# A change to a kernel

A Trainium2 kernel in Tile. Each change is traced through the code before it is run; then its result is given, and at the end why.

## The inputs

From the reference program:

~~~python
kernel_name = 'mk_adj_resnorm_d1_adj_256_054488'
def setup_inputs(seed: int = 0):
    np.random.seed(seed)
    _w = jnp.asarray
    def _rec_inputs():
        import jax
        import jax.numpy as jnp
        _gk = jax.random.key(seed)
        x = -7.109e-05 + 0.9999 * jax.random.normal(jax.random.fold_in(_gk, 1), (8, 2048, 256), jnp.float32)
        _a = jax.random.bernoulli(jax.random.fold_in(_gk, 2), 0.00390625, (2048, 2048))
        _a = jnp.logical_or(_a, jnp.swapaxes(_a, -1, -2))
        _a = jnp.logical_or(_a, jnp.eye(2048, dtype=bool))
        adj = _a.astype(jnp.int32)
        return x, adj
    x, adj = _rec_inputs()
    def _L0_gnn_setup():
        import jax, jax.numpy as jnp
        import numpy as np
        EPS = 1e-05
        def _layernorm(x, g, b):
            mu = jnp.mean(x, axis=-1, keepdims=True)
            var = jnp.mean(jnp.square(x - mu), axis=-1, keepdims=True)
            return (x - mu) * jax.lax.rsqrt(var + EPS) * g + b
        key = jax.random.key(seed)
        ks = jax.random.split(key, 8)
        F, N, C, H = (4096, 64, 256, 8)
        x = jax.random.normal(ks[0], (F, N, C), dtype=jnp.float32)
        adj = jax.random.randint(ks[1], (N, N), 0, 2, dtype=jnp.int32)
        adj = jnp.maximum(adj, jnp.eye(N, dtype=jnp.int32))
        s = 1.0 / np.sqrt(C)
        w_qkv = jax.random.normal(ks[2], (C, 3 * C), dtype=jnp.float32) * s
        w1 = jax.random.normal(ks[3], (C, C), dtype=jnp.float32) * s
        b1 = jnp.zeros((C,), dtype=jnp.float32)
        w2 = jax.random.normal(ks[4], (C, C), dtype=jnp.float32) * s
        b2 = jnp.zeros((C,), dtype=jnp.float32)
        ln1_g = jnp.ones((C,), jnp.float32)
        ln1_b = jnp.zeros((C,), jnp.float32)
        ln2_g = jnp.ones((C,), jnp.float32)
        ln2_b = jnp.zeros((C,), jnp.float32)
        return {'x': x, 'adj': adj, 'w_qkv': w_qkv, 'ln1_g': ln1_g, 'ln1_b': ln1_b, 'ln2_g': ln2_g, 'ln2_b': ln2_b, 'w1': w1, 'b1': b1, 'w2': w2, 'b2': b2}
    _L0_gnn_all = _L0_gnn_setup()
    _L0_gnn_in = {k: v for k, v in _L0_gnn_all.items() if k in ('w_qkv', 'ln1_g', 'ln1_b', 'ln2_g', 'ln2_b', 'w1', 'b1', 'w2', 'b2', )}
    del _L0_gnn_all
    return {
        "x": x,
        "adj": adj,
        "L0_gnn_w_qkv": _L0_gnn_in["w_qkv"],
        "L0_gnn_ln1_g": _L0_gnn_in["ln1_g"],
        "L0_gnn_ln1_b": _L0_gnn_in["ln1_b"],
        "L0_gnn_ln2_g": _L0_gnn_in["ln2_g"],
        "L0_gnn_ln2_b": _L0_gnn_in["ln2_b"],
        "L0_gnn_w1": _L0_gnn_in["w1"],
        "L0_gnn_b1": _L0_gnn_in["b1"],
        "L0_gnn_w2": _L0_gnn_in["w2"],
        "L0_gnn_b2": _L0_gnn_in["b2"],
    }
~~~

## The kernel

This version passes the check below.

~~~python
import math
from collections import deque
from contextlib import ExitStack
import concourse.bass as bass
import concourse.tile as tile
from concourse import mybir
from concourse._compat import with_exitstack
from concourse.masks import make_identity
F32 = mybir.dt.float32
BF16 = mybir.dt.bfloat16
I32 = mybir.dt.int32
F8 = mybir.dt.float8e5
AF = mybir.ActivationFunctionType
ALU = mybir.AluOpType
AX = mybir.AxisListType
P = 128
H = 8
D = 32
CH = 512
EPS = 1e-5
SUM_MIN = 1e-25
SUM_MAX = 1e19
BANK, TURNED, ROOM = -1, -2, -3
MASKED = -57344.0
BIG = 2.0 ** 64
LOWEST = -3.0e38
def stats(nc, small, t, mhalf):
    st = small.tile([P, nc.vector.BN_STATS_DIM], F32, name="st")
    nc.vector.bn_stats(st, t)
    mv = small.tile([P, nc.vector.BN_AGGR_DIM], F32, name="mv")
    nc.vector.bn_aggr(mv, st)
    rs = small.tile([P, 1], F32, name="rs")
    nc.gpsimd.tensor_scalar(rs, mv[:, 1:2], EPS, 1.0, op0=ALU.add, op1=ALU.mult)
    nc.gpsimd.tensor_tensor(rs, rs, mhalf, ALU.pow)
    return mv, rs
def normalize(nc, dst, t, mv, rs):
    nc.vector.tensor_scalar(dst, t, mv[:, 0:1], rs, op0=ALU.subtract, op1=ALU.mult)
@with_exitstack
def fast_path(ctx, tc, cst, x, adj, out, RS):
    nc = tc.nc
    F, N, C = x.shape
    NCK, TPC, MB = N // CH, CH // P, N // P
    dp = ctx.enter_context(tc.tile_pool(name="dp", bufs=1, space=bass.MemoryType.DRAM))
    mkp = ctx.enter_context(tc.tile_pool(name="mkp", bufs=2))
    ld = ctx.enter_context(tc.tile_pool(name="ld", bufs=3))
    kp = ctx.enter_context(tc.tile_pool(name="kp", bufs=2 * NCK + 2))
    qp = ctx.enter_context(tc.tile_pool(name="qp", bufs=NCK + 1))
    vp = ctx.enter_context(tc.tile_pool(name="vp", bufs=2 * NCK + 2))
    pp = ctx.enter_context(tc.tile_pool(name="pp", bufs=10))
    work = ctx.enter_context(tc.tile_pool(name="work", bufs=1))
    yp = ctx.enter_context(tc.tile_pool(name="yp", bufs=2))
    op = ctx.enter_context(tc.tile_pool(name="op", bufs=1))
    small = ctx.enter_context(tc.tile_pool(name="small", bufs=4))
    ps_s = [ctx.enter_context(tc.tile_pool(name=f"ps_s{i}", bufs=1, space=bass.MemoryType.PSUM)) for i in range(3)]
    ps_x = [ctx.enter_context(tc.tile_pool(name=f"ps_x{i}", bufs=1, space=bass.MemoryType.PSUM)) for i in range(2)]
    ctx.enter_context(tc.manual_schedule())
    ident, identb, wqkv, w1s, w2s = cst["ident"], cst["identb"], cst["wqkv"], cst["w1s"], cst["w2s"]
    state = {"pair": 0, "side": None, "turn": 0, "turned": False, "tails": 0}
    def score_pair():
        i = state["pair"]
        state["pair"] = (i + 1) % 3
        return ps_s[i].tile([P, 2, CH], F32, name=f"s{i}")
    def bank(dt=F32):
        shape = [P, CH] if dt == F32 else [P, 2, CH]
        if state["side"] is not None:
            i = 1 - state["side"]
            return ps_x[i].tile(shape, dt, name=f"x{i}")
        i = state["turn"]
        state["turn"] = (i + 1) % 5
        pool = ps_s[i] if i < 3 else ps_x[i - 3]
        return pool.tile(shape, dt, name=f"s{i}" if i < 3 else f"x{i - 3}")
    MD = dp.tile([NCK, P, MB, CH], F8, name="md")
    MK = {}
    def turn_mask(qc, mc):
        if mc == 0:
            MK[0, qc] = mkp.tile([P, MB, CH], F8, name="mask")
        cv = ld.tile([P, TPC, CH], BF16, name="in")
        for half in range(2):
            t = ld.tile([P, 2, CH], I32, name="in")
            q0 = qc * CH + half * 2 * P
            nc.sync.dma_start(t, adj[q0:q0 + 2 * P, mc * CH:(mc + 1) * CH].rearrange("(j p) m -> p j m", p=P))
            nc.vector.tensor_scalar(cv[:, 2 * half:2 * half + 2, :], t, 0.0, MASKED, op0=ALU.is_le, op1=ALU.mult)
            yield 1
        yield 1
        for half in range(2):
            yield BANK
            ps = bank(BF16)
            for r in range(2):
                for j in range(TPC):
                    rr = 2 * half + r
                    nc.tensor.transpose(ps[:, r, j * P:(j + 1) * P], cv[:, j, rr * P:(rr + 1) * P], identb)
            nc.scalar.copy(MK[0, qc][:, mc * TPC + 2 * half:mc * TPC + 2 * half + 2, :], ps, saturate=False)
        if mc == NCK - 1:
            nc.sync.dma_start(MD[qc], MK[0, qc])
    def load_mask(f, qc):
        MK[f, qc] = mkp.tile([P, MB, CH], F8, name="mask")
        nc.sync.dma_start(MK[f, qc], MD[qc])
    QT, KT, V = {}, {}, {}
    def project(f, c):
        xc = ld.tile([P, TPC, C], F32, name="in")
        nc.sync.dma_start(xc, x[f, c * CH:(c + 1) * CH, :].rearrange("(j p) c -> p j c", p=P))
        yield 3
        yield TURNED
        state["turned"] = True
        xT = work.tile([P, 2, CH], F32, name="turned")
        for a in range(2):
            yield BANK
            ps = bank()
            for j in range(TPC):
                nc.tensor.transpose(ps[:, j * P:(j + 1) * P], xc[:, j, a * P:(a + 1) * P], ident)
            nc.scalar.copy(xT[:, a, :], ps)
        yield 1
        for store, pool, name, k0 in ((KT, kp, "kT", C), (QT, qp, "qT", 0)):
            if store is QT:
                QT[f, c] = pool.tile([P, 2, CH], F32, name=name)
            for g in range(2):
                if store is KT:
                    KT[f, c, g] = pool.tile([P, CH], F32, name=name)
                yield BANK
                ps = bank()
                for a in range(2):
                    nc.tensor.matmul(ps, wqkv[:, a, k0 + g * P:k0 + (g + 1) * P], xT[:, a, :],
                                     start=(a == 0), stop=(a == 1))
                nc.scalar.copy(KT[f, c, g] if store is KT else QT[f, c][:, g, :], ps)
        for g in range(2):
            yield BANK
            v = vp.tile([P, TPC, P], F32, name="v")
            ps = bank()
            for j in range(TPC):
                for a in range(2):
                    nc.tensor.matmul(ps[:, j * P:(j + 1) * P], xT[:, a, j * P:(j + 1) * P],
                                     wqkv[:, a, 2 * C + g * P:2 * C + (g + 1) * P], start=(a == 0), stop=(a == 1))
            nc.scalar.copy(v, ps.rearrange("p (j c) -> p j c", c=P))
            V[f, c, g] = v
        state["turned"] = False
    PT, O, OT, RC = {}, {}, {}, {}
    def scores(item):
        f, qc, g, mb = item
        pt = PT[item] = pp.tile([P, 4, CH], F32, name="p")
        ps2 = [score_pair() for _ in range(2)]
        for half in (1, 0):
            for j in range(2):
                r = D * (2 * half + j)
                nc.tensor.matmul(ps2[half][:, j, :], KT[f, mb // TPC, g][r:r + D, (mb % TPC) * P:(mb % TPC + 1) * P],
                                 QT[f, qc][r:r + D, g, :], start=True, stop=True)
        for half, ps in enumerate(ps2):
            nc.vector.tensor_tensor(pt[:, 2 * half:2 * half + 2, :], ps,
                                    MK[f, qc][:, mb, None, :].to_broadcast([P, 2, CH]), ALU.add)
        nc.scalar.activation(pt, pt, AF.Exp, scale=1.0 / math.sqrt(D))
    LAST = MB - 1
    def values(item):
        f, qc, g, mb = item
        grp = (f, qc, g)
        if mb == 0:
            i = state["side"]
            O[grp] = ps_x[i].tile([P, CH], F32, name=f"x{i}")
        for h in range(4):
            r = D * h
            nc.tensor.matmul(O[grp][r:r + D, :], V[f, mb // TPC, g][:, mb % TPC, r:r + D], PT[item][:, h, :],
                             start=(mb == 0), stop=(mb == LAST))
        if mb == LAST:
            OT[grp] = op.tile([P, CH], F32, name=f"oT{g}")
            nc.scalar.copy(OT[grp], O.pop(grp))
    POOLED = (0, 3, 6, 8, 11, 13, 15)
    MOVED = ((1, 4, 7, 10), (2, 5, 9, 12))
    ALONE = 14
    SUM = 4
    def add_up(item):
        f, qc, g, mb = item
        for chain in MOVED:
            if mb in chain[1:]:
                nc.gpsimd.dma_start(PT[f, qc, g, chain[0]], PT.pop(item), accum_op=ALU.add)
        if mb in POOLED[1:]:
            first = PT[f, qc, g, POOLED[0]]
            nc.gpsimd.tensor_tensor(first, first, PT.pop(item), ALU.add)
    def norm(t):
        mv = small.tile([P, TPC, nc.vector.BN_AGGR_DIM], F32, name="mv")
        for j in range(TPC):
            st = small.tile([P, nc.vector.BN_STATS_DIM], F32, name="st")
            nc.vector.bn_stats(st, t[:, j, :])
            nc.vector.bn_aggr(mv[:, j, :], st)
            yield 1
        rs = small.tile([P, TPC], F32, name="rs")
        nc.gpsimd.tensor_scalar(rs, mv[:, :, 1], EPS, 1.0, op0=ALU.add, op1=ALU.mult)
        nc.gpsimd.tensor_tensor(rs, rs, cst["mhalf"], ALU.pow)
        nb = small.tile([P, TPC], F32, name="nb")
        nc.gpsimd.tensor_tensor(nb, mv[:, :, 0], rs, ALU.mult)
        nc.gpsimd.tensor_scalar(nb, nb, -1.0, 1.0, op0=ALU.mult, op1=ALU.mult)
        yield 2
        for j in range(TPC):
            nc.scalar.activation(t[:, j, :], t[:, j, :], AF.Identity, bias=nb[:, j:j + 1], scale=rs[:, j:j + 1])
            yield 1
    def rows(v):
        return v[:, None, :].to_broadcast([P, TPC, C])
    def denominator(f, qc, g):
        grp = (f, qc, g)
        terms = [PT.pop((f, qc, g, ALONE))] + [PT.pop((f, qc, g, chain[0])) for chain in MOVED + (POOLED,)]
        yield BANK
        ps = bank()
        for n, term in enumerate(terms):
            if n == 2:
                yield BANK
            for h in range(4):
                r = D * h
                nc.tensor.matmul(ps[r:r + D, :], cst["ones"], term[:, h, :], start=(n == 0), stop=(n == 3))
        dT = op.tile([P, CH], F32, name="dT")
        nc.scalar.copy(dT, ps)
        yield 1
        yield BANK
        ps = bank()
        for j in range(TPC):
            nc.tensor.transpose(ps[:, j * P:(j + 1) * P], dT[:, j::TPC], ident)
        if g == 0:
            RC[f, qc] = op.tile([P, TPC, H], F32, name="rc")
        rc = RC[f, qc]
        den = ps.rearrange("p (j c) -> p j c", c=P)[:, :, ::D]
        nc.vector.reciprocal(rc[:, :, 4 * g:4 * g + 4], den)
        nc.vector.tensor_tensor(RS[:, 0], RS[:, 0], den, ALU.add)
        nc.vector.tensor_tensor(RS[:, 1], RS[:, 1], den, ALU.min)
        if g == 1:
            start(items.index((f, qc, g, LAST)) + SUM + 2, tail(f, qc), 1)
    def tail(f, qc):
        yield ROOM
        state["tails"] += 1
        rc = RC.pop((f, qc))
        xin = x[f, qc * CH:(qc + 1) * CH, :].rearrange("(p j) c -> p j c", p=P)
        y = yp.tile([P, TPC, C], F32, name="y")
        for gg in range(2):
            oT = OT.pop((f, qc, gg))
            yield BANK
            ps = bank()
            for j in range(TPC):
                nc.tensor.transpose(ps[:, j * P:(j + 1) * P], oT[:, j::TPC], ident)
            nc.vector.tensor_tensor(y[:, :, gg * P:(gg + 1) * P].rearrange("p j (h d) -> p j h d", d=D),
                                    ps.rearrange("p (j h d) -> p j h d", h=4, d=D),
                                    rc[:, :, 4 * gg:4 * gg + 4, None].to_broadcast([P, TPC, 4, D]), ALU.mult)
        yield 1
        nc.gpsimd.dma_start(y, xin, accum_op=ALU.add)
        yield 5
        yield from norm(y)
        yield TURNED
        state["turned"] = True
        yT = work.tile([P, 2, CH], F32, name="turned")
        for a in range(2):
            yield BANK
            ps = bank()
            for j in range(TPC):
                nc.tensor.transpose(ps[:, j * P:(j + 1) * P], y[:, j, a * P:(a + 1) * P], ident)
            nc.scalar.activation(yT[:, a, :], ps, AF.Identity, bias=cst["be1c"][:, a:a + 1], scale=cst["g1c"][:, a:a + 1])
        yield 1
        nc.gpsimd.tensor_tensor(y, y, rows(cst["g1r"]), ALU.mult)
        yield 1
        nc.gpsimd.tensor_tensor(y, y, rows(cst["be1b2r"]), ALU.add)
        hT = work.tile([P, 2, CH], F32, name="hT")
        for d in range(2):
            yield BANK
            ps = bank()
            for a in range(2):
                nc.tensor.matmul(ps, w1s[:, a, d * P:(d + 1) * P], yT[:, a, :], start=(a == 0), stop=(a == 1))
            nc.scalar.activation(hT[:, d, :], ps, AF.Relu, bias=cst["b1s"][:, d:d + 1], scale=1.0)
        state["turned"] = False
        yield 1
        z = y
        for jj in range(0, TPC, 2):
            yield BANK
            ps = bank()
            for j in range(jj, jj + 2):
                for d in range(2):
                    nc.tensor.matmul(ps[:, (j - jj) * C:(j - jj + 1) * C], hT[:, d, j * P:(j + 1) * P], w2s[:, d, :],
                                     start=(d == 0), stop=(d == 1))
            nc.vector.tensor_tensor(z[:, jj:jj + 2, :], ps.rearrange("p (b c) -> p b c", c=C), z[:, jj:jj + 2, :], ALU.add)
        yield 1
        yield from norm(z)
        nc.gpsimd.tensor_tensor(z, z, rows(cst["g2r"]), ALU.mult)
        yield 1
        nc.gpsimd.tensor_tensor(z, z, rows(cst["be2r"]), ALU.add)
        yield 1
        nc.gpsimd.dma_start(z, xin, accum_op=ALU.add)
        yield 7
        yield from norm(z)
        nc.sync.dma_start(out[f, qc * CH:(qc + 1) * CH, :].rearrange("(p j) c -> p j c", p=P), z)
        state["tails"] -= 1
    fill = []
    def start(t, gen, rank=2):
        fill.append([t, gen, 1, rank])
        fill.sort(key=lambda e: e[3])
    def advance(t, banks):
        for e in list(fill):
            while e[0] <= t:
                if e[2] == BANK:
                    if not banks:
                        break
                    banks -= 1
                elif e[2] == TURNED and state["turned"] or e[2] == ROOM and state["tails"] == 2:
                    break
                e[2] = next(e[1], None)
                if e[2] is None:
                    fill.remove(e)
                    break
                if e[2] > 0:
                    e[0] = t + e[2]
    def mask_ahead(qc):
        for mc in range(NCK):
            yield from turn_mask(qc, mc)
    items = [(f, qc, g, mb) for f in range(F) for qc in range(NCK) for g in range(2) for mb in range(MB)]
    LEAD = 2
    AHEAD = [(NCK - 2, 0, MB // 2), (NCK - 1, 0, MB // 2), (NCK - 1, 1, 0), (NCK - 1, 1, MB // 2)]
    for c in range(NCK):
        for _ in project(0, c):
            pass
        for _ in turn_mask(0, c):
            pass
    state["side"] = 0
    for k in range(LEAD):
        scores(items[k])
    for t, (f, qc, g, mb) in enumerate(items):
        if mb == 0 and t:
            state["side"] = 1 - state["side"]
        if f == 0 and g == 0 and mb == 0 and qc + 1 < NCK:
            start(t, mask_ahead(qc + 1))
        if g == 1 and mb == 0 and (f or qc == NCK - 1) and (f + 1 < F or qc + 1 < NCK):
            load_mask(f + (qc + 1) // NCK, (qc + 1) % NCK)
        if f + 1 < F and (qc, g, mb) in AHEAD:
            start(t, project(f + 1, AHEAD.index((qc, g, mb))))
        if mb:
            hurry = (g, qc) == (1, NCK - 1) or (f and g == qc == 0 and mb < MB // 2)
            advance(t, 2 if hurry and mb % 2 else 1)
        if t + LEAD < len(items):
            nf, _, ng, nmb = items[t + LEAD]
            t0 = t
            while (nf, nmb // TPC, 1) not in V:
                advance(t0, 1)
                t0 += 1
            scores(items[t + LEAD])
        values(items[t])
        add_up(items[t])
        if mb == LAST:
            start(t + SUM, denominator(f, qc, g), 0)
    t = len(items)
    while fill:
        t += 1
        advance(t, 1)
@with_exitstack
def general_path(ctx, tc, cst, x, adj, out):
    nc = tc.nc
    F, N, C = x.shape
    NT, NCK, TPC = N // P, N // CH, CH // P
    keep = ctx.enter_context(tc.tile_pool(name="gkeep", bufs=1))
    wk = ctx.enter_context(tc.tile_pool(name="gwork", bufs=1))
    small = ctx.enter_context(tc.tile_pool(name="gsmall", bufs=2))
    psp = ctx.enter_context(tc.tile_pool(name="gps", bufs=2, space=bass.MemoryType.PSUM))
    ident = cst["ident"]
    wqkv, w1s, w2s = cst["wqkv"], cst["w1s"], cst["w2s"]
    qsel = keep.tile([P, 2], F32, name="qsel")
    for i in range(4):
        for par in range(2):
            nc.gpsimd.memset(qsel[i * D:(i + 1) * D, par:par + 1], 1.0 / math.sqrt(D) / BIG if i % 2 == par else 0.0)
    KT = keep.tile([P, 2, N], F32, name="gk")
    QT = keep.tile([P, 2, N], F32, name="gq")
    V = keep.tile([P, NT, C], F32, name="gv")
    with tc.For_i(0, F, 1) as f:
        for c in range(NCK):
            xc = wk.tile([P, TPC, C], F32, name="gx")
            nc.sync.dma_start(xc, x[bass.ds(f, 1), c * CH:(c + 1) * CH, :].rearrange("o (j p) c -> p (o j) c", p=P))
            xT = wk.tile([P, 2, CH], F32, name="gxT")
            ps = psp.tile([P, 2, CH], F32, name="g")
            for a in range(2):
                for j in range(TPC):
                    nc.tensor.transpose(ps[:, a, j * P:(j + 1) * P], xc[:, j, a * P:(a + 1) * P], ident)
            nc.scalar.copy(xT, ps)
            for dst, k0 in ((KT, C), (QT, 0)):
                ps = psp.tile([P, 2, CH], F32, name="g")
                for g in range(2):
                    for a in range(2):
                        nc.tensor.matmul(ps[:, g, :], wqkv[:, a, k0 + g * P:k0 + (g + 1) * P], xT[:, a, :],
                                         start=(a == 0), stop=(a == 1))
                nc.scalar.copy(dst[:, :, c * CH:(c + 1) * CH], ps)
            ps = psp.tile([P, 2, CH], F32, name="g")
            psv = ps.rearrange("p a (b c) -> p (a b) c", c=C)
            for j in range(TPC):
                for a in range(2):
                    nc.tensor.matmul(psv[:, j, :], xT[:, a, j * P:(j + 1) * P], wqkv[:, a, 2 * C:],
                                     start=(a == 0), stop=(a == 1))
            nc.scalar.copy(V[:, c * TPC:(c + 1) * TPC, :], psv)
        with tc.For_i(0, N, P) as n0:
            xs = wk.tile([P, C], F32, name="gxs")
            nc.sync.dma_start(xs, x[bass.ds(f, 1), bass.ds(n0, P), :].rearrange("o p c -> p (o c)"))
            ai = wk.tile([P, N], I32, name="gai")
            nc.sync.dma_start(ai, adj[bass.ds(n0, P), :])
            adjs = wk.tile([P, N], F32, name="gadj")
            nc.vector.tensor_scalar(adjs, ai, 0.0, -1.0, op0=ALU.is_le, op1=ALU.mult)
            q = wk.tile([P, 2, P], F32, name="gqn")
            nc.vector.tensor_copy(q, QT[:, :, bass.ds(n0, P)])
            qz = wk.tile([P, 2, 2, P], F32, name="gqz")
            for par in range(2):
                nc.vector.tensor_scalar(qz[:, :, par, :], q, qsel[:, par:par + 1], None, op0=ALU.mult)
            y = wk.tile([P, C], F32, name="gy")
            for h in range(H):
                g, i = divmod(h, 4)
                j, par = divmod(i, 2)
                sm = wk.tile([P, N], F32, name="gsm")
                mx = small.tile([P, NCK], F32, name="gmx")
                for mc in range(NCK):
                    ps = psp.tile([P, CH], F32, name="g")
                    nc.tensor.matmul(ps, qz[64 * j:64 * j + 64, g, par, :],
                                     KT[64 * j:64 * j + 64, g, mc * CH:(mc + 1) * CH], start=True, stop=True)
                    nc.vector.tensor_tensor_reduce(
                        out=sm[:, mc * CH:(mc + 1) * CH], in0=ps, in1=adjs[:, mc * CH:(mc + 1) * CH], scale=BIG,
                        scalar=LOWEST, op0=ALU.add, op1=ALU.max, accum_out=mx[:, mc:mc + 1])
                nb = small.tile([P, 1], F32, name="gnb")
                nc.vector.tensor_reduce(nb, mx, AX.X, ALU.max, negate=True)
                sums = small.tile([P, 1], F32, name="gsum")
                nc.scalar.activation(sm, sm, AF.Exp, bias=nb, scale=1.0, accum_out=sums)
                rsum = small.tile([P, 1], F32, name="grs")
                nc.vector.reciprocal(rsum, sums)
                o = psp.tile([P, D], F32, name="go")
                for mc in range(NCK):
                    pt = psp.tile([P, TPC, P], F32, name="g")
                    for r in range(TPC):
                        nc.tensor.transpose(pt[:, r, :], sm[:, mc * CH + r * P:mc * CH + (r + 1) * P], ident)
                    pts = wk.tile([P, TPC, P], F32, name="gpt")
                    nc.scalar.copy(pts, pt)
                    for r in range(TPC):
                        m = mc * TPC + r
                        nc.tensor.matmul(o, pts[:, r, :], V[:, m, h * D:(h + 1) * D], start=(m == 0), stop=(m == NT - 1))
                nc.vector.tensor_scalar(y[:, h * D:(h + 1) * D], o, rsum, None, op0=ALU.mult)
            nc.vector.tensor_tensor(y, y, xs, ALU.add)
            mv, rs = stats(nc, small, y, cst["mhalf"][:, 0:1])
            normalize(nc, y, y, mv, rs)
            nc.vector.tensor_tensor(y, y, cst["g1r"], ALU.mult)
            nc.vector.tensor_tensor(y, y, cst["be1r"], ALU.add)
            py = psp.tile([P, 2, P], F32, name="g")
            for a in range(2):
                nc.tensor.transpose(py[:, a, :], y[:, a * P:(a + 1) * P], ident)
            yT = wk.tile([P, 2, P], F32, name="gyT")
            nc.scalar.copy(yT, py)
            ph = psp.tile([P, 2, P], F32, name="g")
            for d in range(2):
                for a in range(2):
                    nc.tensor.matmul(ph[:, d, :], w1s[:, a, d * P:(d + 1) * P], yT[:, a, :], start=(a == 0), stop=(a == 1))
            hT = wk.tile([P, 2, P], F32, name="ghT")
            for d in range(2):
                nc.scalar.activation(hT[:, d, :], ph[:, d, :], AF.Relu, bias=cst["b1s"][:, d:d + 1], scale=1.0)
            pf = psp.tile([P, C], F32, name="g")
            for d in range(2):
                nc.tensor.matmul(pf, hT[:, d, :], w2s[:, d, :], start=(d == 0), stop=(d == 1))
            z = wk.tile([P, C], F32, name="gz")
            nc.vector.tensor_tensor(z, pf, y, ALU.add)
            nc.vector.tensor_tensor(z, z, cst["b2r"], ALU.add)
            mv, rs = stats(nc, small, z, cst["mhalf"][:, 0:1])
            normalize(nc, z, z, mv, rs)
            nc.vector.tensor_tensor(z, z, cst["g2r"], ALU.mult)
            nc.vector.tensor_tensor(z, z, cst["be2r"], ALU.add)
            nc.vector.tensor_tensor(z, z, xs, ALU.add)
            mv, rs = stats(nc, small, z, cst["mhalf"][:, 0:1])
            normalize(nc, z, z, mv, rs)
            nc.sync.dma_start(out[bass.ds(f, 1), bass.ds(n0, P), :].rearrange("o p c -> p (o c)"), z)
@with_exitstack
def kernel_body(
    ctx: ExitStack,
    tc: tile.TileContext,
    x: bass.AP,
    adj: bass.AP,
    w_qkv: bass.AP,
    ln1_g: bass.AP,
    ln1_b: bass.AP,
    ln2_g: bass.AP,
    ln2_b: bass.AP,
    w1: bass.AP,
    b1: bass.AP,
    w2: bass.AP,
    b2: bass.AP,
    out: bass.AP,
):
    nc = tc.nc
    F, N, C = x.shape
    assert C == H * D == 2 * P and N % CH == 0
    NCK, TPC = N // CH, CH // P
    const = ctx.enter_context(tc.tile_pool(name="const", bufs=1))
    cst = {}
    def weight(name, src):
        t = cst[name] = const.tile([P, 2, src.shape[1]], F32, name=name)
        nc.scalar.dma_start(t, src.rearrange("(a p) k -> p a k", p=P))
    def row_of(pool, name, v):
        t = cst[name] = pool.tile([P, C], F32, name=name)
        nc.scalar.dma_start(t, bass.AP(tensor=v.tensor, offset=v.offset, ap=[[0, P], [1, C]]))
    def cols_of(name, v):
        t = cst[name] = const.tile([P, 2], F32, name=name)
        nc.scalar.dma_start(t, v.rearrange("(a p) -> p a", p=P))
    weight("wqkv", w_qkv)
    weight("w1s", w1)
    weight("w2s", w2)
    cols_of("b1s", b1)
    cols_of("g1c", ln1_g)
    cols_of("be1c", ln1_b)
    for name, v in (("g1r", ln1_g), ("g2r", ln2_g), ("be2r", ln2_b), ("be1b2r", ln1_b)):
        row_of(const, name, v)
    with tc.tile_pool(name="tmp", bufs=1) as tmp:
        row_of(tmp, "b2r", b2)
        nc.gpsimd.tensor_tensor(cst["be1b2r"], cst["be1b2r"], cst.pop("b2r"), ALU.add)
    cst["ident"] = const.tile([P, P], F32, name="ident")
    make_identity(nc, cst["ident"])
    cst["identb"] = const.tile([P, P], BF16, name="identb")
    nc.vector.tensor_copy(cst["identb"], cst["ident"])
    cst["ones"] = const.tile([P, D], F32, name="ones")
    nc.gpsimd.memset(cst["ones"], 1.0)
    cst["mhalf"] = const.tile([P, TPC], F32, name="mhalf")
    nc.gpsimd.memset(cst["mhalf"], -0.5)
    RS = const.tile([P, 2, TPC, H // 2], F32, name="RS")
    nc.gpsimd.memset(RS[:, 0], 0.0)
    nc.gpsimd.memset(RS[:, 1], 1.0)
    fast_path(tc, cst, x, adj, out, RS)
    with tc.tile_pool(name="gd", bufs=1) as gd, \
            tc.tile_pool(name="gdp", bufs=1, space=bass.MemoryType.PSUM) as gdp:
        ok = gd.tile([P, 2], F32, name="ok")
        nc.vector.tensor_reduce(ok[:, 0:1], RS[:, 0].rearrange("p a b -> p (a b)"), AX.X, ALU.add)
        nc.vector.tensor_reduce(ok[:, 1:2], RS[:, 1].rearrange("p a b -> p (a b)"), AX.X, ALU.min)
        nc.vector.tensor_scalar(ok[:, 0:1], ok[:, 0:1], SUM_MAX, None, op0=ALU.is_le)
        nc.vector.tensor_scalar(ok[:, 1:2], ok[:, 1:2], SUM_MIN, None, op0=ALU.is_ge)
        ps = gdp.tile([2, 1], F32, name="okp")
        nc.tensor.matmul(ps, ok, cst["ones"][:, 0:1], start=True, stop=True)
        n_ok = gd.tile([2, 1], F32, name="nok")
        nc.vector.tensor_copy(n_ok, ps)
        ps1 = gdp.tile([1, 1], F32, name="okq")
        nc.tensor.matmul(ps1, n_ok, cst["ones"][0:2, 0:1], start=True, stop=True)
        bad = gd.tile([1, 1], I32, name="bad")
        nc.vector.tensor_scalar(bad, ps1, 2.0 * P, None, op0=ALU.is_lt)
        flag = nc.values_load(bad[0:1, 0:1], min_val=0, max_val=1)
    with tc.If(flag > 0):
        with tc.tile_pool(name="grow", bufs=1) as grow:
            row_of(grow, "be1r", ln1_b)
            row_of(grow, "b2r", b2)
            general_path(tc, cst, x, adj, out)
_PRE = "L0_gnn_"
_INS = ["x", "adj"] + [_PRE + n for n in ("w_qkv", "ln1_g", "ln1_b", "ln2_g", "ln2_b", "w1", "b1", "w2", "b2")]
_OUTS = [((8, 2048, 256), "float32")]
def kernel(**inputs):
    import numpy as _np
    import concourse.bacc as _bacc
    import concourse.tile as _tile
    from concourse import mybir as _mybir
    from concourse.bass_utils import run_bass_kernel_spmd as _run
    nc = _bacc.Bacc("TRN2", target_bir_lowering=False, num_devices=1)
    arrays, args = {}, []
    for name in _INS:
        a = _np.ascontiguousarray(inputs[name])
        arrays[f"in_{name}_dram"] = a
        args.append(nc.dram_tensor(f"in_{name}_dram", a.shape, _mybir.dt.from_np(a.dtype), kind="ExternalInput").ap())
    for i, (shape, dtype) in enumerate(_OUTS):
        dt = _mybir.dt.from_np(_np.dtype(dtype))
        args.append(nc.dram_tensor(f"out_{i}_dram", shape, dt, kind="ExternalOutput").ap())
    with _tile.TileContext(nc) as tc:
        kernel_body(tc, *args)
    r = _run(nc, [arrays], core_ids=[0])
    return r.results[0]["out_0_dram"]
~~~

## The check

Each version is built for the chip and then run in the instruction-level simulator with its race detector on. The run must end, and the outputs must be finite and agree with the reference within bounds. A version can fail by a data race, a semaphore race, a deadlock, NaN or inf, wrong values, a read of memory that it has not written, or a refusal by the build. The simulator fills memory that was never written with NaN and refuses most reads of bytes that still belong to an earlier tile. Tile gives a tile its slot at its first write; tiles of one tag take their slots in the order in which the code first writes them, while other ready work may be reordered; a deadlock over slots is found when the kernel is built. The race detector takes semaphore waits and drains, with what follows from them, as order. Queue order serves between TensorE's matmuls and transposes, except in the row-tile case below; on another engine it does not order a compute instruction's write after an earlier compute instruction's read, whatever the distance. It also counts as data races, when nothing orders them, two engines on one PSUM bank and 32-partition quadrant, reads included; two matmuls from different row tiles of one tiling mode into one bank and quadrant; and two Pool instructions in which different Q7 cores both read or both write the same 16 partitions, the cores being counted from each operand's start partition. A wait on an engine's compute instruction covers its earlier compute instructions. Most reads of SBUF or PSUM bytes last written under another tensor's name are refused, padding included.

## Change 1, to the kernel above

~~~diff
--- before.py
+++ after.py
@@ -20,7 +20,7 @@
 EPS = 1e-5
 SUM_MIN = 1e-25
 SUM_MAX = 1e19
-BANK, TURNED, ROOM = -1, -2, -3
+BANK, TURNED, ROOM, INPUTS = -1, -2, -3, -10
 MASKED = -57344.0
 BIG = 2.0 ** 64
 LOWEST = -3.0e38
@@ -40,11 +40,12 @@
     nc = tc.nc
     F, N, C = x.shape
     NCK, TPC, MB = N // CH, CH // P, N // P
+    LD = 3
     dp = ctx.enter_context(tc.tile_pool(name="dp", bufs=1, space=bass.MemoryType.DRAM))
     mkp = ctx.enter_context(tc.tile_pool(name="mkp", bufs=2))
-    ld = ctx.enter_context(tc.tile_pool(name="ld", bufs=3))
+    ld = ctx.enter_context(tc.tile_pool(name="ld", bufs=LD))
     kp = ctx.enter_context(tc.tile_pool(name="kp", bufs=2 * NCK + 2))
-    qp = ctx.enter_context(tc.tile_pool(name="qp", bufs=NCK + 1))
+    qp = ctx.enter_context(tc.tile_pool(name="qp", bufs=2 * NCK + 2))
     vp = ctx.enter_context(tc.tile_pool(name="vp", bufs=2 * NCK + 2))
     pp = ctx.enter_context(tc.tile_pool(name="pp", bufs=10))
     work = ctx.enter_context(tc.tile_pool(name="work", bufs=1))
@@ -69,17 +70,26 @@
         state["turn"] = (i + 1) % 5
         pool = ps_s[i] if i < 3 else ps_x[i - 3]
         return pool.tile(shape, dt, name=f"s{i}" if i < 3 else f"x{i - 3}")
+    live = [None] * LD
+    def take(shape, dt):
+        live.pop(0)
+        live.append(ld.tile(shape, dt, name="in"))
+        return live[-1]
+    def give(t):
+        live[:] = [None if u is t else u for u in live]
     MD = dp.tile([NCK, P, MB, CH], F8, name="md")
     MK = {}
     def turn_mask(qc, mc):
         if mc == 0:
             MK[0, qc] = mkp.tile([P, MB, CH], F8, name="mask")
-        cv = ld.tile([P, TPC, CH], BF16, name="in")
-        for half in range(2):
-            t = ld.tile([P, 2, CH], I32, name="in")
+        yield INPUTS - 3
+        cv = take([P, TPC, CH], BF16)
+        ts = [take([P, 2, CH], I32) for _ in range(2)]
+        for half, t in enumerate(ts):
             q0 = qc * CH + half * 2 * P
             nc.sync.dma_start(t, adj[q0:q0 + 2 * P, mc * CH:(mc + 1) * CH].rearrange("(j p) m -> p j m", p=P))
             nc.vector.tensor_scalar(cv[:, 2 * half:2 * half + 2, :], t, 0.0, MASKED, op0=ALU.is_le, op1=ALU.mult)
+            give(t)
             yield 1
         yield 1
         for half in range(2):
@@ -90,49 +100,60 @@
                     rr = 2 * half + r
                     nc.tensor.transpose(ps[:, r, j * P:(j + 1) * P], cv[:, j, rr * P:(rr + 1) * P], identb)
             nc.scalar.copy(MK[0, qc][:, mc * TPC + 2 * half:mc * TPC + 2 * half + 2, :], ps, saturate=False)
+        give(cv)
         if mc == NCK - 1:
             nc.sync.dma_start(MD[qc], MK[0, qc])
     def load_mask(f, qc):
         MK[f, qc] = mkp.tile([P, MB, CH], F8, name="mask")
         nc.sync.dma_start(MK[f, qc], MD[qc])
-    QT, KT, V = {}, {}, {}
-    def project(f, c):
-        xc = ld.tile([P, TPC, C], F32, name="in")
+    QT, KT, V, XT = {}, {}, {}, {}
+    XD = [dp.tile([NCK, P, 2, CH], F32, name=f"xd{f}") for f in range(F)]
+    def turn(f, c):
+        yield INPUTS - 2
+        xc, xT = take([P, TPC, C], F32), take([P, 2, CH], F32)
         nc.sync.dma_start(xc, x[f, c * CH:(c + 1) * CH, :].rearrange("(j p) c -> p j c", p=P))
         yield 3
-        yield TURNED
-        state["turned"] = True
-        xT = work.tile([P, 2, CH], F32, name="turned")
         for a in range(2):
             yield BANK
             ps = bank()
             for j in range(TPC):
                 nc.tensor.transpose(ps[:, j * P:(j + 1) * P], xc[:, j, a * P:(a + 1) * P], ident)
             nc.scalar.copy(xT[:, a, :], ps)
-        yield 1
-        for store, pool, name, k0 in ((KT, kp, "kT", C), (QT, qp, "qT", 0)):
-            if store is QT:
-                QT[f, c] = pool.tile([P, 2, CH], F32, name=name)
-            for g in range(2):
-                if store is KT:
-                    KT[f, c, g] = pool.tile([P, CH], F32, name=name)
-                yield BANK
-                ps = bank()
-                for a in range(2):
-                    nc.tensor.matmul(ps, wqkv[:, a, k0 + g * P:k0 + (g + 1) * P], xT[:, a, :],
-                                     start=(a == 0), stop=(a == 1))
-                nc.scalar.copy(KT[f, c, g] if store is KT else QT[f, c][:, g, :], ps)
+        give(xc)
+        nc.sync.dma_start(XD[f][c], xT)
+        XT[f, c] = xT
+        yield 1
         for g in range(2):
             yield BANK
-            v = vp.tile([P, TPC, P], F32, name="v")
-            ps = bank()
-            for j in range(TPC):
-                for a in range(2):
-                    nc.tensor.matmul(ps[:, j * P:(j + 1) * P], xT[:, a, j * P:(j + 1) * P],
-                                     wqkv[:, a, 2 * C + g * P:2 * C + (g + 1) * P], start=(a == 0), stop=(a == 1))
-            nc.scalar.copy(v, ps.rearrange("p (j c) -> p j c", c=P))
-            V[f, c, g] = v
-        state["turned"] = False
+            QT[f, c, g] = channels(qp, "qT", xT, g * P)
+        give(xT)
+    def channels(pool, name, xT, k0):
+        ps = bank()
+        for a in range(2):
+            nc.tensor.matmul(ps, wqkv[:, a, k0:k0 + P], xT[:, a, :], start=(a == 0), stop=(a == 1))
+        t = pool.tile([P, CH], F32, name=name)
+        nc.scalar.copy(t, ps)
+        return t
+    def project(f, c, g, xT=None):
+        if xT is None:
+            while (f, c) not in XT:
+                yield 1
+            yield INPUTS - 1
+            xT = take([P, 2, CH], F32)
+            nc.sync.dma_start(xT, XD[f][c])
+            yield 3
+        yield BANK
+        KT[f, c, g] = channels(kp, "kT", xT, C + g * P)
+        yield BANK
+        ps = bank()
+        for j in range(TPC):
+            for a in range(2):
+                nc.tensor.matmul(ps[:, j * P:(j + 1) * P], xT[:, a, j * P:(j + 1) * P],
+                                 wqkv[:, a, 2 * C + g * P:2 * C + (g + 1) * P], start=(a == 0), stop=(a == 1))
+        v = vp.tile([P, TPC, P], F32, name="v")
+        nc.scalar.copy(v, ps.rearrange("p (j c) -> p j c", c=P))
+        V[f, c, g] = v
+        give(xT)
     PT, O, OT, RC = {}, {}, {}, {}
     def scores(item):
         f, qc, g, mb = item
@@ -142,7 +163,7 @@
             for j in range(2):
                 r = D * (2 * half + j)
                 nc.tensor.matmul(ps2[half][:, j, :], KT[f, mb // TPC, g][r:r + D, (mb % TPC) * P:(mb % TPC + 1) * P],
-                                 QT[f, qc][r:r + D, g, :], start=True, stop=True)
+                                 QT[f, qc, g][r:r + D, :], start=True, stop=True)
         for half, ps in enumerate(ps2):
             nc.vector.tensor_tensor(pt[:, 2 * half:2 * half + 2, :], ps,
                                     MK[f, qc][:, mb, None, :].to_broadcast([P, 2, CH]), ALU.add)
@@ -291,7 +312,7 @@
                     if not banks:
                         break
                     banks -= 1
-                elif e[2] == TURNED and state["turned"] or e[2] == ROOM and state["tails"] == 2:
+                elif e[2] < INPUTS and any(u is not None for u in live[:INPUTS - e[2]]) or e[2] == TURNED and state["turned"] or e[2] == ROOM and state["tails"] == 2:
                     break
                 e[2] = next(e[1], None)
                 if e[2] is None:
@@ -304,11 +325,18 @@
             yield from turn_mask(qc, mc)
     items = [(f, qc, g, mb) for f in range(F) for qc in range(NCK) for g in range(2) for mb in range(MB)]
     LEAD = 2
-    AHEAD = [(NCK - 2, 0, MB // 2), (NCK - 1, 0, MB // 2), (NCK - 1, 1, 0), (NCK - 1, 1, MB // 2)]
+    NEXT = {(1, 1): [(turn, 0)], (3, 1): [(turn, 1)], (3, 8): [(project, 0, 0)], (5, 1): [(turn, 2)],
+            (5, 8): [(project, 1, 0)], (6, 0): [(turn, 3)], (6, 4): [(project, 2, 0)], (6, 8): [(project, 3, 0)],
+            (6, 12): [(project, 0, 1)], (7, 0): [(project, 1, 1)], (7, 4): [(project, 2, 1)], (7, 8): [(project, 3, 1)]}
     for c in range(NCK):
-        for _ in project(0, c):
+        for _ in turn(0, c):
+            pass
+        for _ in project(0, c, 0, XT[0, c]):
             pass
         for _ in turn_mask(0, c):
+            pass
+    for c in range(NCK):
+        for _ in project(0, c, 1):
             pass
     state["side"] = 0
     for k in range(LEAD):
@@ -317,18 +345,18 @@
         if mb == 0 and t:
             state["side"] = 1 - state["side"]
         if f == 0 and g == 0 and mb == 0 and qc + 1 < NCK:
-            start(t, mask_ahead(qc + 1))
+            start(t, mask_ahead(qc + 1), 1)
         if g == 1 and mb == 0 and (f or qc == NCK - 1) and (f + 1 < F or qc + 1 < NCK):
             load_mask(f + (qc + 1) // NCK, (qc + 1) % NCK)
-        if f + 1 < F and (qc, g, mb) in AHEAD:
-            start(t, project(f + 1, AHEAD.index((qc, g, mb))))
+        if f + 1 < F:
+            for what, *which in NEXT.get((2 * qc + g, mb), []):
+                start(t, what(f + 1, *which), 1)
         if mb:
-            hurry = (g, qc) == (1, NCK - 1) or (f and g == qc == 0 and mb < MB // 2)
-            advance(t, 2 if hurry and mb % 2 else 1)
+            advance(t, 1)
         if t + LEAD < len(items):
             nf, _, ng, nmb = items[t + LEAD]
             t0 = t
-            while (nf, nmb // TPC, 1) not in V:
+            while (nf, nmb // TPC, ng) not in V:
                 advance(t0, 1)
                 t0 += 1
             scores(items[t + LEAD])
~~~

### Trace

1. Hunks in order.
- `INPUTS = -10`, a new yield code; `LD = 3` is still the `ld` depth.
- `qp`: 10 slots of [P, CH] fp32 in place of 5 of [P, 2, CH].
- `live`, `take`, `give`: trace-time book of the three "in" tiles.
- `turn_mask`: yields -13, takes `cv` and two `ts` at once.
- `XD`: 8 DRAM tiles; `turn` writes `xT` (now tag "in"), stores it, makes QT; `project` makes KT and V for one g.
- `scores` reads `QT[f, qc, g]`.
- `advance` gates on `live`.
- `NEXT` replaces `AHEAD`; new prologue; ranks 1; one bank a tick; the `V` loop tests `ng`.

2. Space. "qT": 10 × 2048 = 5 × 4096 = 20480 bytes. Every "in" tile is 4096 bytes (cv 4·512·2, ts 2·512·4, xc 4·256·4, xT 2·512·4). "turned" stays for `yT`. SBUF and PSUM totals do not move. Operands: fp32 SBUF into matmul, scalar copies out of PSUM, a plain sync DMA between SBUF and DRAM; all legal.

3. The gate. For -13, `live[:3]` must be all None; for -12 `live[:2]`; for -11 `live[:1]`. A take therefore follows the traced last use of the tile allocated three earlier. Within one `take` group the first writes come in allocation order for xc then xT. In `turn_mask` t0 is written before cv; t1 follows; three tiles for three slots.

4. Prologue, where `for _ in ...: pass` ignores the gate. c=0: xc, xT taken; xc loaded, transposed, done; xT written, stored, read by Q. `project(0, 0, 0, XT[0, 0])` reads the same xT after `give(xT)`, with no take between, so its slot is not yet requested. `turn_mask`: t0's DMA gets the third slot, cv needs a slot and xc's is free, t1 needs xT's or t0's; xT's readers (Q, K, V matmuls, XD store) and t0's, the mask `tensor_scalar`, are all traced earlier. c=1: xc and xT need two of the three slots, all finished by the transposes before. No cycle. The second loop reads `XD[0][c]`, written by `nc.sync.dma_start(XD[f][c], xT)` on a pool tile under the same name. kT and v hold 8 of 10 slots; qT 8 of 10.

5. Do kT, v slots suffice for frame f+1? Group index G = 2·qc+g, tick t = 16G+mb. Old tiles: g=0 chunk c last read in group 6 at mb 4c+3 (scores two ticks sooner), g=1 in group 7. New tiles: #1 at (3,8), #2 at (5,8) fill the two spare slots. #3 starts at (6,4): three ticks for the load, so K comes at mb ≥ 7, after old chunk 0 (values at mb 3). #4 at (6,8) comes at mb ≥ 11, chunks 0, 1 free. #5 at (6,12): K at mb ≥ 15 needs chunk 2, free since mb 11. #6 at (7,1)+3 needs chunk 3 g0, free at (6,15). #7 at (7,4)+3 uses g1 chunk 0, free at (7,3); #8 at (7,8)+3 uses chunk 1, free at (7,7). Delay only makes these later, which is safe.

6. qT. Old tile of group G ends with its last scores at (G,13). `turn` 0 takes the spares. `turn` 1 at (3,1) needs groups 0, 1 done; `turn` 2 at (5,1) groups 2, 3; `turn` 3 at (6,0) groups 4, 5, the last scores of 5 traced at (5,13). All earlier than the new writes.

7. Is `QT[f+1, 0, 0]` present when read? Scores of (f+1,0,0,0) come at (7,14), behind `while (nf, 0, 0) not in V`. That V needs only `XT`, set before the Q yields; but `turn` precedes `project` in the stable rank-1 order and takes the bank first, so Q is done before K. The loop likewise guards later chunks.

8. Frame 0, masks. Is `MK[0, qc+1]` complete by scores at t=32·(qc+1)−2+mb? mask_ahead(1) from t=0: each chunk is gate, takes at T, T+1, T+2, banks at T+3, T+4; the next chunk starts at T+4. Chunk 0 takes at t=1, banks 4, 5; chunk 1 banks 8, 9; chunk 2 banks 12, 13; chunk 3 takes at 13; t=16 has mb 0 and no advance, banks 17, 18. Denominator at 19 onward. `turn(1,0)` from 17 waits on `live[:2]` until 18. Done long before 30.

9. mask_ahead(2), t=32. Rank-0 denominators start at 16G+15+4 and use 3 banks; `tail(0,0)` starts at 31+6=37 with rank 1, now sorted behind the mask generator since ranks tie. Chunk 0 takes at 33; denominator banks at 35, 36; tick 37: `yield 1` postpones it to 37, where it yields BANK with the bank present and consumes it. So mask banks 38, 39; chunk 1: 42, 43; chunk 2: 46, 47; chunk 3 takes 47; 48 skipped; t1 at 49, 50 yield, banks wanted at 51; denominator 51–53; mask 54, 55. `turn(1,1)` from 49 needs `live[:2]` None: after takes [cv, t0, t1] cv is live[0], so it waits until 55 and cannot slip between chunks. Needed from t=62: met. Between chunks the mask generator, earlier in the list, retakes at once. mask_ahead(3) repeats at 64–87, with `turn(1,2)` from 81 and `project` from 88; needed from 94.

10. mkp has 2 slots. `MK[0,2]` first written at 38; `MK[0,0]` last read at t=29 and by the `MD[0]` store. `load_mask` lines are unchanged; `MD[qc]` stores are traced before frame 1 loads.

11. PSUM hazard: `denominator` holds one bank across `yield BANK` at n==2. It is rank 0, first in the list, and with one bank a tick takes consecutive ticks, so no other `bank()` intervenes. Start mb=3, end mb=5, no side flip. The catch-up loop `advance(t0, 1)` runs `t0` ahead: could a denominator start early? At (f+1,0,0) waits, the denominator of group 7 may run one or more ticks early, but only after `add_up` of mb 15, since `start` is called there; its terms are traced. On mb=0 ticks the loop could call `bank()` after the side flip: it uses side 1−side, the bank of the group just ended, whose `OT` copy is traced. At mb 14, 15 it uses the other side likewise.

12. Could `advance` stall for ever or lag? Bank demand a frame: denominators 24, tails 4 × 8 = 32, turns 16, projects 16: 88 of 120 ticks. The `live` gates wait only on generators that hold tiles and need only banks. TURNED is now set only by tails, and released after hT. Does a late tail collide with `oT` (bufs=1)? `tail(f,qc)` needs its first oT bank before the next `oT0` write at mb 15 of the following group, ten ticks after its start. At 37: mask 38, 39, tail 40, 41, before 47. After group 7 (tail at next frame tick 5): project (7,8) started at 120 and is ahead; at most a few banks are left. ROOM: the previous tail has 32 ticks plus a second `y` slot. `rc` (bufs=1) is next written at 16G+21, later still. Groups 6–7 are tightest: tail(f,2) starts at 101, turn 3 (started 96, takes 97, banks from 100) is ahead: denominator 99–101, turn 102, 103, then 104, 105; project (6,4) was listed at 100, before the tail: its gate `live[:1]`, load, banks by about 106–107; the tail, gets 108, 109 or sooner. The `oT0` write is at 111. Project (6,8) is listed behind the tail. Margin two ticks.

13. Weighing. No step reached a fault. The riskiest new access is the XD reload, closed by `while (f, c) not in XT` after the tracked store; the thinnest margin is the `oT0` slot in step 12, which would show as a build deadlock. The forecast is a pass.

Verdict before the run: it passes the check (chance of passing: 77 in 100).

### Result

The version deadlocked.

~~~text
DeadlockException: Deadlock detected!
Tile oT0_3063 (needed by I-3064, InstTensorCopy from kernel.py::184) is waiting for a slot of tag 'oT0' (without tag= or offset=, a tile's tag is its name) of pool 'op' (bufs=1); all of that tag's slots are held by oT0_2267.
Tile x0_3084 (needed by I-3085, InstMatmult from kernel.py::133) is waiting for a slot of tag 'x0' (without tag= or offset=, a tile's tag is its name) of pool 'ps_x0' (bufs=1); all of that tag's slots are held by x0_2700.
Tile in_3109 (needed by I-3110, InstDMACopy from kernel.py::143) is waiting for a slot of tag 'in' (without tag= or offset=, a tile's tag is its name) of pool 'ld' (bufs=3); all of that tag's slots are held by in_2952, in_3001, in_3047.
If the tiles on a line above must be live at the same time, raise bufs= for their tag or give some of them another tag.
  line 580, in kernel: with _tile.TileContext(nc) as tc:
~~~

## Trying a fix

The first message line is the root: the `oT0` tile written by `nc.scalar.copy(OT[grp], O.pop(grp))` for group 6 of frame 0 at tick 111 finds `oT0_2267`, of group 4, unread. Its reader `tail(0, 2)` starts at 101, enters `advance` at 102 and wants a bank, but rank 1 now also holds generators listed before it. Banks go to `turn` 2 (103-105), `project` 1 (106, 107), `project` 2 (108, 109) and `turn` 3 (110, 111). Step 12 named this slot but claimed a two-tick margin. `x0_3084` and `in_3109` follow: `x0_2700` awaits the blocked copy. The rank-1 `start` lines for `mask_ahead` and `NEXT` set it off. A tail must precede them but follow `denominator`, which holds a bank over two ticks; rank 0 could slip a later denominator behind it. Ranking `tail` between covers both lines.

~~~diff
--- before.py
+++ after.py
@@ -240,5 +240,5 @@
         nc.vector.tensor_tensor(RS[:, 1], RS[:, 1], den, ALU.min)
         if g == 1:
-            start(items.index((f, qc, g, LAST)) + SUM + 2, tail(f, qc), 1)
+            start(items.index((f, qc, g, LAST)) + SUM + 2, tail(f, qc), 0.5)
     def tail(f, qc):
         yield ROOM
~~~

`tail(0, 2)` now takes banks 102 and 103, well before 111. No slot count changes. The new risk is lateness elsewhere: the last mask bank of `mask_ahead(3)` moves to tick 95, needed at 108; the g=0 projections end by about 122, before 126, and those of g=1 by about 140, before 142. The `V` loop guards projections, not masks. A race or slot fault hidden by the deadlock remains possible, but the recount favours a pass. Chance of passing: 79 in 100.

The patched version passed the check.

The pass confirms that tracing a tail ahead of masks, turns and projections, but behind denominators, removes the deadlock. It does not confirm the hand-counted ticks in the tries, and the patched version was not run on a chip. The patch cures the fault: the old `oT0` is read before its slot is wanted. It gives up the equal rank of tails and the other generators. Leaving out the rank 1 at both `start` lines, `mask_ahead` and `NEXT`, would restore the same order.

## Why change 1 failed

The rule comes from the code and the message. Tag `oT0` has one slot, so `tail` must be traced reading the old tile before `nc.scalar.copy(OT[grp], O.pop(grp))` writes the next one.

The passing kernel protected this with rank 1 for tails and rank 2 for masks and projections: whatever the backlog, only denominators and older tails could take a bank first.

On a chip. The build stops while the instructions are being ordered, so no program exists and nothing reaches a chip.

The trace in hindsight. Step 12 asked the right question and miscounted: "turn 3 (started 96, takes 97, banks from 100)". It assumed that `live[:2]` was clear at 97 and that nothing older was queued. At 97, `turn` 2 and `project(1, 1, 0)` still held "in" tiles. Both, and `tail(0, 1)`, stood ahead in `fill` and still needed banks. `turn` 3 takes at 107.

The error starts in step 9: "mask_ahead(3) repeats at 64–87". At 64, `turn` 1 and `project(1, 0, 0)` held "in" tiles, the last of them until 73, so the masks end at 91.

Step 12's "88 of 120 ticks" also omits frame 0's 24 mask banks. ROOM does not hold the tail up: `tail(0, 0)` runs from 38 to 95, so `tail(0, 2)` passes that gate at 102 and then waits only for a bank.

Carrying `fill` and `live` tick by tick from 55 to 111 would have shown the unread `oT0`.

To carry over. When a change alters the ranks or bank budget of a hand-written trace-time scheduler, carry its queue and gates forward tick by tick through the busiest frame, backlog included. Check that each reader of a one-slot tile is traced before that tag's next write.
